# A change to a kernel

A Trainium2 kernel in raw Bass. Each change is traced through the code before it is run; then its result is given, and at the end why.

## The inputs

From the reference program:

~~~python
kernel_name = 'mk_sandwich_d1_jaxref_r4_61a4e9'
~~~

The reference program's inputs, by name, type and shape:

~~~text
L0_attn_x: float32 [8, 512, 256]
L0_attn_W_in: float32 [256, 1024]
L0_attn_b_in: float32 [1024]
L0_attn_conv_w: float32 [512, 1, 4]
L0_attn_conv_b: float32 [512]
L0_attn_W_bc: float32 [512, 1024]
L0_attn_b_bc: float32 [1024]
L0_attn_log_decay: float32 [512]
L0_attn_W_out: float32 [512, 256]
L0_attn_b_out: float32 [256]
L0_ffn_attention_mask: float32 [4, 1, 1024, 1024]
L0_ffn_position_ids: int32 [4, 1024]
L0_ffn_router_w: float32 [256, 1]
L0_ffn_router_b: float32 [1]
L0_ffn_wq: float32 [256, 256]
L0_ffn_wk: float32 [256, 256]
L0_ffn_wv: float32 [256, 256]
L0_ffn_wo: float32 [256, 256]
L0_ffn_w1: float32 [256, 1024]
L0_ffn_w2: float32 [1024, 256]
L0_ffn_ln1: float32 [256]
L0_ffn_ln2: float32 [256]
~~~

## The kernel

This version passes the check below. Parts that the changes do not touch are left out, as marked.

~~~python
from contextlib import ExitStack
import numpy as np
import concourse.bass as bass
from concourse import mybir
P = 128
NB, NT, D = 8, 512, 256
DI, TAPS = 512, 4
H, HD, F = 16, 16, 1024
NP_ROWS, S_TAB = 4, 1024
SLOTS = int(0.125 * NT)
KC = SLOTS - 1
TT = NT // P
KD, KI, KF = D // P, DI // P, F // P
PAIRS = NB // 2
# ... lines 15 to 24 left out
C_W, C_UNSEL, C_COS, C_SIN, C_MROW, C_OROW = D, D + 1, D + 2, D + 10, D + 18, D + 19
PAY = D + 20
TCW = PAY - C_COS
HALF = HD // 2
K_ID, K_TRI, K_IOTA, K_INV, K_MROW, K_OROW, K_HEAD, K_SEL = 0, 128, 640, 704, 712, 744, 776, 784
K_ALL = 785
# ... lines 31 to 53 left out
        self.sem, self.n, self.index = sem, len(events), {e: k + 1 for k, e in enumerate(events)}
    def at(self, rep, event=None):
        return rep * self.n + (self.index[event] if event is not None else self.n)
def began(rep):
    return not isinstance(rep, int) or rep >= 0
def build(nc, x, W_in, b_in, conv_w, conv_b, W_bc, b_bc, log_decay, W_out, b_out, mask, pos, router_w,
          router_b, wq, wk, wv, wo, w1, w2, ln1, ln2, consts, out):
    ctx = ExitStack()
    with ctx:
        def sb(name, shape, dt=F32):
            return ctx.enter_context(nc.sbuf_tensor(name, [P] + list(shape), dt))
        def semaphore(name):
            return ctx.enter_context(nc.semaphore(name))
        def signal(name, events):
            return Signal(semaphore(name), events)
        WinH, WinL = sb("WinH", [KD, 2 * DI], F32R), sb("WinL", [KD, 2 * DI], F32R)
        WbcH, WbcL = sb("WbcH", [KI, 2 * DI], F32R), sb("WbcL", [KI, 2 * DI], F32R)
        WoutH, WoutL = sb("WoutH", [KI, D], F32R), sb("WoutL", [KI, D], F32R)
        Wqkv, Wo = sb("Wqkv", [KD, 3 * D]), sb("Wo", [KD, D])
        W1, W2 = sb("W1", [KD, F]), sb("W2", [KF, D])
        K = sb("K", [K_ALL])
# ... lines 75 to 77 left out
        rw, bout, rb = sb("rw", [D]), sb("bout", [D]), sb("rb", [1])
        decay, hbin, vbias = sb("decay", [KI]), sb("hbin", [KI]), sb("vbias", [KI])
        tokc = sb("tokc", [NB, TT, TCW])
        X = sb("X", [2, TT, D])
        LNH, LNL = sb("LNH", [KD, NT], F32R), sb("LNL", [KD, NT], F32R)
        U = sb("U", [2, TAPS - 1 + NT])
        V = sb("V", [2, NT])
        S = sb("S", [2, NT])
        SH, SL = sb("SH", [KI, NT], F32R), sb("SL", [KI, NT], F32R)
        G = sb("G", [KI, NT])
        Y = sb("Y", [2, NT])
# ... lines 89 to 91 left out
        YH, YL = sb("YH", [KI, NT], F32R), sb("YL", [KI, NT], F32R)
        A = sb("A", [TT, D])
        HB = sb("HB", [TT, D])
        XR, junk = HB, HB[:, 0:2, :].rearrange("p i d -> p (i d)")
        pay = sb("pay", [2, TT, PAY])
        onehot = sb("onehot", [2, TT, SLOTS])
# ... lines 98 to 101 left out
        nge, tie, rank = sb("nge", [TT]), sb("tie", [TT]), sb("rank", [TT])
# ... lines 103 to 124 left out
        idx = sb("idx", [2], U32)
# ... lines 126 to 133 left out
        bank = [ctx.enter_context(nc.psum_tensor(f"bank{i}", [P, 512], F32)) for i in range(8)]
# ... lines 135 to 137 left out
        x_in, xr_in, out_stored, mask_in, scattered = (semaphore(n) for n in (
# ... lines 139 to 141 left out
        set_pool = signal("set_pool", ["wbc"])
# ... lines 143 to 145 left out
        T4, C4 = range(TT), range(KI)
# ... lines 147 to 153 left out
        u_out = signal("u_out", [f"{k}{c}" for c in C4 for k in "uv"])
        g_out = signal("g_out", [f"g{c}" for c in C4])
        conv = signal("conv", [f"{c}{j}" for c in C4 for j in range(TAPS - 1)])
        s_hi, s_lo = signal("s_hi", [f"{k}{c}" for c in C4 for k in ("", "r")]), signal("s_lo", [f"{c}" for c in C4])
        wbc = signal("wbc", [f"{k}{c}" for c in C4 for k in "bc"])
        b_out_ = signal("b_out", [f"{c}" for c in C4])
        ssm = signal("ssm", [f"{k}{c}" for c in C4 for k in ("scan", "c", "y")])
        y_hi, y_lo = signal("y_hi", [f"{c}" for c in C4]), signal("y_lo", [f"{c}" for c in C4])
        wout = signal("wout", [f"{i}" for i in T4])
        post = signal("post", [f"a{i}" for i in T4] + [f"{k}{i}" for k in ("as", "aa") for i in T4] + ["ave", "aneg"]
# ... lines 164 to 170 stand in the diff
        bpe = signal("slots_pe", ["gather", "hnT", "maskT", "qk", "v", "mask", "qkT", "s0", "s1", "at0", "at1", "pv",
                                  "oT", "wo", "hn2T", "w1a", "w1b", "w2"])
        bact = signal("slots_act", ["gs", "hnT", "hnTT0", "hnTT1", "v00", "v01", "v10", "v11", "ms", "qT", "exp", "at0", "oT", "hn2T",
                                    "ge0", "ge1"])
        bdve = signal("slots_dve", ["idx", "st", "ag", "ve", "hs", "ss", "ssve", "hn", "mt", "r1", "r2", "r3", "q1",
                                    "q2", "kb0", "kb1", "sc0", "sc1", "max", "sub", "at1", "rden", "on", "x1s",
                                    "ss2", "ss2ve", "hn2", "x2", "ws", "ho", "f", "fst", "fag", "fve", "fn", "os"])
        bpool = signal("slots_roots", ["h", "hn", "hn2", "f"])
        x_rows = x.rearrange("b (i p) d -> b p i d", p=P)
        out_rows = out.rearrange("b (i p) d -> b p i d", p=P)
# ... lines 181 to 195 stand in the diff
            for step in ROW:
                name, k = step
                if name in BEFORE:
                    if not first:
                        do(name, t - 1, 1 - q, k)
                elif name in NEXT:
                    if not last:
# ... lines 203 to 212 stand in the diff
            do("pre_n", 0, 0, 0)
            do("turn", 0, 0, 0)
# ... lines 215 to 227 stand in the diff
            return isinstance(t, int) and t == n
        @block.sync
        def _(sp):
            sp.dma_start(K[:, :], consts).then_inc(s_k, 16)
            sp.dma_start(X[:, 0], x_rows[0]).then_inc(x_in, 16)
            sp.dma_start(rawin, W_in.rearrange("(k p) n -> p k n", p=P)).then_inc(s_win, 16)
            for v, r, n in ((b_in, R_BIN, 8), (b_bc, R_BBC, 8), (conv_b, R_CB, 4), (log_decay, R_LD, 4),
                            (ln1, R_LN1, 2), (ln2, R_LN2, 2)):
                sp.dma_start(rows[r:r + n, :], v.rearrange("(r p) -> r p", p=P)).then_inc(s_vec, 16)
            sp.dma_start(posi[0:16, :], pos[:, 0:NT].rearrange("b (i p) -> b i p", p=P)).then_inc(s_vec, 16)
            sp.dma_start(convw[:, :, :], conv_w.rearrange("(c p) o j -> p c (o j)", p=P)).then_inc(s_vec, 16)
            sp.dma_start(rw[:, :], router_w.rearrange("d o -> o d").to_broadcast([P, D])).then_inc(s_vec, 16)
            sp.dma_start(bout[:, :], b_out.rearrange("(o d) -> o d", o=1).to_broadcast([P, D])).then_inc(s_vec, 16)
            sp.dma_start(rb[:, :], router_b.rearrange("(o d) -> o d", o=1).to_broadcast([P, 1])).then_inc(s_vec, 16)
            sp.dma_start(rawbc, W_bc.rearrange("(k p) n -> p k n", p=P)).then_inc(s_wbc, 16)
            sp.dma_start(rawout, W_out.rearrange("(k p) n -> p k n", p=P)).then_inc(s_wout, 16)
            sp.dma_start(X[:, 1], x_rows[1]).then_inc(x_in, 16)
            for j, w in enumerate((wq, wk, wv)):
                sp.dma_start(Wqkv[:, :, j * D:(j + 1) * D], w.rearrange("(k p) n -> p k n", p=P)).then_inc(s_wb, 16)
            sp.dma_start(Wo[:, :, :], wo.rearrange("(k p) n -> p k n", p=P)).then_inc(s_wb, 16)
            sp.dma_start(W1[:, :, :], w1.rearrange("(k p) n -> p k n", p=P)).then_inc(s_wb, 16)
            sp.dma_start(W2[:, :, :], w2.rearrange("(k p) n -> p k n", p=P)).then_inc(s_wb, 16)
            def residual(t):
                if began(t - 1):
                    sp.wait_ge(ranked.sem, ranked.at(t - 1))
                sp.dma_start(XR[:, :, :], x_rows[t]).then_inc(xr_in, 16)
            def next_x(t, q):
                if began(t - 2):
                    sp.wait_ge(turned.sem, turned.at(t - 2))
# ... lines 257 to 263 stand in the diff
            store(0)
            residual(1)
            with sp.Fori(1, PAIRS - 1) as p:
# ... lines 267 to 278 left out
            sp.wait_ge(out_stored, 16 * NB)
            sp.wait_ge(scattered, 16 * PAIRS)
        @block.tensor
        def _(pe):
            def split_product(o, wh, wl, ah, al, n_k, w_cols, a_cols, done, weights_move):
                n = 0
                for k in range(n_k):
                    for w, a in ((wh, ah), (wh, al), (wl, ah)):
                        ws, as_ = w[:, k, w_cols], a[:, k, a_cols]
                        l, r = (as_, ws) if weights_move else (ws, as_)
                        mm = pe.matmul(o, l, r, start=(n == 0), stop=(n == 3 * n_k - 1))
                        n += 1
                mm.then_inc(done, 1)
# ... lines 292 to 296 left out
            def turn(t, q, k):
                if k == 0:
# ... lines 299 to 301 left out
                    if not is_row(t, 1):
                        if began(t - 3):
                            pe.wait_ge(ranked.sem, ranked.at(t - 3, "tie3"))
                    if began(t - 1):
                        pe.wait_ge(ln_lo.sem, ln_lo.at(t - 1))
                else:
                    pe.wait_ge(ln_hi.sem, ln_hi.at(t, "k0"))
                    pe.wait_ge(ln_lo.sem, ln_lo.at(t, "k0"))
# ... lines 310 to 322 stand in the diff
                    elif j == 1 and began(t - 1):
                        pe.wait_ge(ssm.sem, ssm.at(t - 1, f"c{c + 2}"))
                elif j == 0:
                    pe.wait_ge(u_out.sem, u_out.at(t, f"v{c - 2}"))
                else:
                    pe.wait_ge(g_out.sem, g_out.at(t, f"g{c - 2}"))
# ... lines 329 to 368 stand in the diff
                if is_row(t, NB - 1) or is_row(t, NB - 2):
                    if began(t - 1):
                        pe.wait_ge(ranked.sem, ranked.at(t - 1))
                else:
                    pe.wait_ge(ln_lo.sem, ln_lo.at(t + 2))
                for i in T4:
                    pe.transpose(TURN[:, i * P:(i + 1) * P],
# ... lines 376 to 382 stand in the diff
                        mm = pe.matmul(B5[half_rows[q], 0:PAY], onehot[:, q, i, :], pay[:, q, i, :],
                                       start=(i == 0), stop=(i == TT - 1))
                mm.then_inc(bpe.sem, 1)
            def b2(r):
# ... lines 387 to 389 left out
                mm.then_inc(bpe.sem, 1)
# ... lines 391 to 393 left out
                mm.then_inc(bpe.sem, 1)
            def b3(r):
# ... lines 396 to 410 left out
            def b4(r):
# ... lines 412 to 415 left out
            def b5(r):
# ... lines 417 to 428 left out
            def b6(r):
# ... lines 430 to 435 left out
            def b7(r):
# ... lines 437 to 444 left out
                pe.wait_ge(bdve.sem, bdve.at(r, "on"))
# ... lines 446 to 448 left out
            def b9(r):
# ... lines 450 to 458 left out
            def b11(r):
                pe.wait_ge(bact.sem, bact.at(r, "hn2T"))
                for m in range(KF):
# ... lines 462 to 464 left out
                    if m % 4 == 3:
                        mm.then_inc(bpe.sem, 1)
            def b12(r):
# ... lines 468 to 470 left out
                mm.then_inc(bpe.sem, 1)
            B = [b1, b2, b3, b4, b5, b6, b7, b8, b9, b10, b11, b12]
            def do(name, t, q, k):
# ... lines 474 to 484 stand in the diff
                    B[k - 1](t)
            run_all(pe, do)
        @block.scalar
        def _(act):
            act.wait_ge(s_win, 16)
            act.copy(WinH[:, :, :], rawin).then_inc(set_act.sem, 1)
            flat = tokc[:, :, :, :].rearrange("p b i c -> p (b i) c")
            def setup_more():
                act.wait_ge(set_dve.sem, set_dve.at(0, "cols"))
                act.activation(decay[:, :], cols[:, R_LD:R_LD + KI], ACT.Exp).then_inc(set_act.sem, 1)
                act.mul(hbin[:, :], cols[:, R_BIN + KI:R_BIN + 2 * KI], 0.5).then_inc(set_act.sem, 1)
                act.wait_ge(s_wbc, 16)
                act.copy(WbcH[:, :, :], rawbc).then_inc(set_act.sem, 1)
                act.wait_ge(s_wout, 16)
                act.mul(WoutH[:, :, :], rawout, 0.5).then_inc(set_act.sem, 1)
            def trig():
                act.wait_ge(set_dve.sem, set_dve.at(0, "ang16"))
                act.activation(flat[:, :, HALF:2 * HALF], ang, ACT.Sin).then_inc(set_act.sem, 1)
                act.activation(flat[:, :, 0:HALF], red, ACT.Sin).then_inc(set_act.sem, 1)
# ... lines 504 to 510 left out
            def post_n(t):
                act.wait_ge(roots_post.sem, roots_post.at(t, "ma"))
                scale_tiles(1, lambda i: A[:, i, :], lambda i: A[:, i, :], scaled)
            def post_h(t, q):
                act.wait_ge(roots_post.sem, roots_post.at(t, "mx1"))
                scale_tiles(2, lambda i: HB[:, i, :], lambda i: pay[:, q, i, 0:D], scaled)
            def post_z(t):
                act.wait_ge(roots_post.sem, roots_post.at(t, "h"))
                act.wait_ge(scaled.sem, scaled.at(t, "h3"))
                act.wait_ge(post.sem, post.at(t, "w3"))
                for i in T4:
                    act.activation(A[:, i, :], HB[:, i, :], ACT.Copy, scale=rs[:, 3, i:i + 1]).then_inc(scaled.sem, 1)
            def turn(t, k):
                act.wait_ge(turned.sem, turned.at(t, f"t{k}"))
# ... lines 525 to 531 stand in the diff
                        act.wait_ge(s_hi.sem, s_hi.at(t - 1, f"r{c + 2}"))
                else:
# ... lines 534 to 542 stand in the diff
                if c >= 2:
                    act.wait_ge(s_lo.sem, s_lo.at(t, f"{c - 2}"))
                elif began(t - 1):
                    act.wait_ge(s_lo.sem, s_lo.at(t - 1, f"{c + 2}"))
                act.activation(S[:, c % 2, :], V[:, c % 2, :], ACT.Silu).then_inc(s_hi.sem, 1)
# ... lines 548 to 569 stand in the diff
                if began(t - 1):
                    act.wait_ge(wout.sem, wout.at(t - 1))
                act.copy(YH[:, c, :], Y[:, c % 2, :]).then_inc(y_hi.sem, 1)
            def b1(r):
                act.wait_ge(bpe.sem, bpe.at(r, "gather"))
                act.copy(GS, B5[:, 0:PAY]).then_inc(bact.sem, 1)
            def b2(r):
                act.wait_ge(bpe.sem, bpe.at(r, "hnT"))
                act.copy(HT, B6[:, 0:D].rearrange("p (k n) -> p k n", k=KD)).then_inc(bact.sem, 1)
                for k in range(KD):
                    act.copy(HTT[:, k, :, :].rearrange("p q (e n) -> p q e n", e=2),
                             B6[:, k * P:(k + 1) * P].rearrange("p (q n) -> p q n", q=2).unsqueeze(2)
                             .to_broadcast([P, 2, 2, SLOTS])).then_inc(bact.sem, 1)
            def b3(r):
                act.wait_ge(bpe.sem, bpe.at(r, "v"))
# ... lines 585 to 588 left out
                act.wait_ge(bpe.sem, bpe.at(r, "mask"))
                act.copy(MS, B7[:, 0:SLOTS]).then_inc(bact.sem, 1)
            def b4(r):
                act.wait_ge(bpe.sem, bpe.at(r, "qkT"))
                act.copy(QT, B5[:, 0:D].rearrange("p (k n) -> p k n", k=KD)).then_inc(bact.sem, 1)
            def b5(r):
# ... lines 595 to 597 left out
            def b6(r):
                act.wait_ge(bpe.sem, bpe.at(r, "at0"))
                act.copy(AT[:, 0:4, :], B6[:, :].rearrange("p (h n) -> p h n", h=4)).then_inc(bact.sem, 1)
            def b7(r):
                act.wait_ge(bpe.sem, bpe.at(r, "oT"))
                act.copy(HT, B6[:, 0:D].rearrange("p (k n) -> p k n", k=KD)).then_inc(bact.sem, 1)
            def b8(r):
                act.wait_ge(bpe.sem, bpe.at(r, "hn2T"))
                act.copy(HT, B6[:, 0:D].rearrange("p (k n) -> p k n", k=KD)).then_inc(bact.sem, 1)
            def b9(r):
                for g in range(2):
                    act.wait_ge(bpe.sem, bpe.at(r, "w1a" if g == 0 else "w1b"))
                    act.activation(GE[:, 4 * g:4 * g + 4, :], bank[6 + g][:, :].rearrange("p (h n) -> p h n", h=4),
                                   ACT.Gelu_apprx_tanh).then_inc(bact.sem, 1)
            AT_STEP = {1: b1, 2: b2, 3: b3, 4: b4, 5: b5, 6: b6, 8: b7, 10: b8, 11: b9}
            def do(name, t, q, k):
                if name == "turn":
                    turn(t, k)
# ... lines 616 to 626 stand in the diff
                    pre_n(t, q)
                elif name == "post_n":
                    post_n(t)
                elif name == "post_h":
                    post_h(t, q)
# ... lines 632 to 640 stand in the diff
        @block.gpsimd
        def _(pool):
            def root(which, sig, rep, event, done, root_event, mean=True):
                pool.wait_ge(sig.sem, sig.at(rep, event))
                pool.tensor_tensor(rs[:, which, :], ve[:, which, :], half[:, :], ALU.pow).then_inc(done.sem, 1)
                if mean:
                    pool.wait_ge(done.sem, done.at(rep, root_event))
                    pool.tensor_tensor(negr[:, which, :], neg[:, which, :], rs[:, which, :], ALU.mult).then_inc(done.sem, 1)
            def setup_pool():
                pool.wait_ge(set_act.sem, set_act.at(0, "wbc"))
                pool.tensor_tensor(WbcL[:, :, :], rawbc, WbcH[:, :, :].bitcast(F32), ALU.subtract).then_inc(set_pool.sem, 1)
            def slo(t, c):
                pool.wait_ge(s_hi.sem, s_hi.at(t, f"r{c}"))
                pool.tensor_tensor(SL[:, c, :], S[:, c % 2, :], SH[:, c, :].bitcast(F32), ALU.subtract).then_inc(s_lo.sem, 1)
            def ylo(t, c):
                pool.wait_ge(y_hi.sem, y_hi.at(t, f"{c}"))
                pool.tensor_tensor(YL[:, c, :], Y[:, c % 2, :], YH[:, c, :].bitcast(F32), ALU.subtract).then_inc(y_lo.sem, 1)
# ... lines 658 to 676 stand in the diff
                pool.tensor_tensor(brs[:, :], bve[:, :], bhalf, ALU.pow).then_inc(bpool.sem, 1)
            def b1(r):
                broot(r, "ve")
# ... lines 680 to 682 left out
            def b13(r):
                broot(r, "fve")
                pool.wait_ge(bdve.sem, bdve.at(r, "os"))
                pool.wait_ge(out_stored, (r * 2 + 1) * 16 + 16)
                pool.tensor_tensor(spare[:, 1:2], bhalf, bhalf, ALU.mult)
                pool.indirect_dma_start(out_flat, bass.IndirectOffsetOnAxis(ap=idx[:, 1:2], axis=0),
                                        OS, None).then_inc(scattered, 16)
                pool.wait_ge(scattered, r * 16 + 16)
            def do(name, t, q, k):
                if name == "pre_s":
                    root(0, pre, t, "neg", roots, "x")
                elif name == "turn" and k == 1 and is_row(t, 0):
                    setup_pool()
                elif name == "silu":
                    slo(t, k)
                elif name == "yhi":
                    ylo(t, k)
                elif name == "post_a":
                    post_a(t, q)
                elif name == "post_n":
                    post_n(t, q)
                elif name == "post_x":
                    root(2, post, t, "xneg", roots_post, "x1")
                    root(3, post, t, "hve", roots_post, "h", mean=False)
                elif name == "post_z":
                    post_z(t, q)
                elif name == "slots":
                    if k == 1:
                        pair[0] = t + 1
                        b1(t)
                    elif k == 9:
                        broot(t, "ss2ve")
                    elif k == 13:
                        b13(t)
# ... lines 717 to 719 left out
        def _(dve):
# ... lines 721 to 728 left out
            def setup_first():
# ... lines 730 to 736 left out
                setup(dve.tensor_tensor(vbias[:, :], vbias[:, :], cols[:, R_CB:R_CB + KI], ALU.add))
            def setup_more():
                dve.wait_ge(set_act.sem, set_act.at(0, "edecay"))
                setup(dve.tensor_scalar(decay[:, :], decay[:, :], 1.0, None, ALU.add))
                setup(dve.reciprocal(decay[:, :], decay[:, :]))
                dve.wait_ge(set_act.sem, set_act.at(0, "wout"))
                setup(dve.scalar_tensor_tensor(WoutL[:, :, :].rearrange("p k n -> p (k n)"),
                                               big[:, 6144:7168], 0.5,
# ... lines 745 to 751 stand in the diff
                pb = tpos[:, :].unsqueeze(2).to_broadcast([P, NB * TT, HALF])
                fb = K[:, K_INV:K_INV + HALF].unsqueeze(1).to_broadcast([P, NB * TT, HALF])
                setup(dve.tensor_tensor(ang, pb, fb, ALU.mult))
                for shift, dst in ((0.25, red), (0.0, ang)):
                    setup(dve.tensor_scalar(trn, ang, 1.0 / TWO_PI, shift, ALU.mult, ALU.add))
                    setup(dve.tensor_scalar(trn, trn, MAGIC, None, ALU.add))
                    setup(dve.tensor_scalar(trn, trn, MAGIC, None, ALU.subtract))
                    src = ang
                    for part in (PI_A, PI_B, PI_C, PI_D):
                        setup(dve.scalar_tensor_tensor(dst, trn, -part, src, ALU.mult, ALU.add))
                        src = dst
                setup(dve.tensor_scalar(red, red, float(np.pi / 2), None, ALU.add))
                setup(dve.tensor_copy(tokc[:, :, :, C_MROW - C_COS],
# ... lines 765 to 783 stand in the diff
                for i in T4:
                    dve.bn_aggr(mv[:, which, i, :], stats[:, which, i, :]).then_inc(sig.sem, 1)
                dve.wait_ge(sig.sem, sig.at(t, f"{tag[1]}3"))
                dve.tensor_scalar(ve[:, which, :], mv[:, which, :, 1], eps, None, ALU.add).then_inc(sig.sem, 1)
                dve.tensor_scalar(neg[:, which, :], mv[:, which, :, 0], -1.0, None, ALU.mult).then_inc(sig.sem, 1)
            def pre_s(t, q):
                dve.wait_ge(x_in, t * 16 + 16)
                statistics(0, pre, t, ("st", "ag"), lambda i: X[:, q, i, :], 1e-5, "ve")
            def turn(t, k):
                dve.wait_ge(ln_hi.sem, ln_hi.at(t, f"k{k}"))
                dve.tensor_tensor(LNL[:, k, :], TURN[:, :], LNH[:, k, :].bitcast(F32), ALU.subtract).then_inc(ln_lo.sem, 1)
            def convolve(t, c):
                for j in range(TAPS - 1):
                    if j == 0:
                        dve.wait_ge(u_out.sem, u_out.at(t, f"v{c}"))
                    else:
                        dve.wait_ge(conv.sem, conv.at(t, f"{c}{j - 1}"))
                    dve.scalar_tensor_tensor(V[:, c % 2, :], U[:, c % 2, j:j + NT], convw[:, c, j:j + 1],
                                             V[:, c % 2, :], ALU.mult, ALU.add).then_inc(conv.sem, 1)
            def scan(t, c):
# ... lines 804 to 820 stand in the diff
                    dve.wait_ge(out_stored, (t - 1) * 16 + 16)
# ... lines 822 to 834 stand in the diff
                dve.tensor_tensor(ve[:, 3, :], ve[:, 3, :], rs[:, 2, :], ALU.mult).then_inc(post.sem, 1)
                dve.wait_ge(post.sem, post.at(t, "v2"))
                dve.tensor_scalar(ve[:, 3, :], ve[:, 3, :], 1e-5, None, ALU.add).then_inc(post.sem, 1)
            def post_h(t, q):
                for i in T4:
                    dve.wait_ge(scaled.sem, scaled.at(t, f"h{i}"))
                    dve.tensor_tensor_reduce(out=A[:, i, :], in0=HB[:, i, :], in1=rw[:, :], scale=1.0, scalar=0.0,
# ... lines 842 to 852 stand in the diff
                                      accum_out=nge[:, i:i + 1]).then_inc(ranked.sem, 1)
                    dve.wait_ge(ranked.sem, ranked.at(t, f"nge{i}"))
# ... lines 855 to 867 stand in the diff
            def b1(r):
                dve.wait_ge(bact.sem, bact.at(r, "gs"))
                link(dve.tensor_copy(idx[:, :], GS[:, C_MROW:C_OROW + 1]), r, "idx")
# ... lines 871 to 887 left out
            def b2(r):
                dve.wait_ge(bpe.sem, bpe.at(r, "maskT"))
                link(dve.tensor_copy(MT, B7[:, :].rearrange("p (k n) -> p k n", k=TT)), r, "mt")
            def b3(r):
# ... lines 892 to 903 left out
            def b4(r):
# ... lines 905 to 912 left out
            def b5(r):
# ... lines 914 to 924 left out
            def b6(r):
                dve.wait_ge(bpe.sem, bpe.at(r, "at1"))
                dve.tensor_copy(AT[:, 4:8, :], B7[:, :].rearrange("p (h n) -> p h n", h=4)).then_inc(bdve.sem, 1)
            def b7(r):
# ... lines 929 to 933 left out
            def b9(r):
                dve.wait_ge(bpe.sem, bpe.at(r, "wo"))
                link(dve.tensor_tensor(X1S, B5[:, 0:D], HS, ALU.add), r, "x1s")
                rms(r, X1S, "ss2", "hn2")
            def b12(r):
                dve.wait_ge(bpe.sem, bpe.at(r, "w2"))
# ... lines 940 to 942 left out
                link(dve.scalar_tensor_tensor(FS, X1S, bws[:, 0:1], FS, ALU.mult, ALU.add), r, "f")
# ... lines 944 to 947 left out
                link(dve.tensor_scalar(bve[:, :], bmv[:, 1:2], 1e-5, None, ALU.add), r, "fve")
            def b13(r):
                dve.wait_ge(bpool.sem, bpool.at(r, "f"))
                link(dve.tensor_scalar(FS, FS, bmv[:, 0:1], brs[:, 0:1], ALU.subtract, ALU.mult), r, "fn")
                dve.tensor_tensor(OS, FS, GS[:, 0:D], ALU.add).then_inc(bdve.sem, 1)
            AT_STEP = {1: b1, 2: b2, 3: b3, 4: b4, 5: b5, 6: b6, 7: b7, 9: b9, 12: b12, 13: b13}
            pair = [None]
            def do(name, t, q, k):
                if name == "pre_s":
                    pre_s(t, q)
                    if is_row(t, 0):
# ... lines 959 to 981 stand in the diff
_INS = ["L0_attn_x", "L0_attn_W_in", "L0_attn_b_in", "L0_attn_conv_w", "L0_attn_conv_b", "L0_attn_W_bc",
        "L0_attn_b_bc", "L0_attn_log_decay", "L0_attn_W_out", "L0_attn_b_out", "L0_ffn_attention_mask",
# ... lines 984 to 997 left out
~~~

## The check

Each version is built for the chip and then run in the instruction-level simulator with its race detector on. The run must end, and the outputs must be finite and agree with the reference within bounds. A version can fail by a data race, a semaphore race, a deadlock, NaN or inf, wrong values, a read of memory that it has not written, or a refusal by the build. The simulator fills memory that was never written with NaN and refuses most reads of bytes that still belong to an earlier tile.

## Change 1, to the kernel above

~~~diff
--- before.py
+++ after.py
@@ -164,7 +164,7 @@
                       + [f"{k}{i}" for k in ("xs", "xg") for i in T4] + ["xve", "xneg"] + ["v1", "v2", "hve"]
                       + [f"w{i}" for i in T4] + ["wb"])
         scaled = signal("scaled", [f"{k}{i}" for k in "nhz" for i in T4])
-        x1_out = signal("x1_out", ["tokc", "x1", "out"])
+        x1_out = signal("x1_out", ["tokc"] + [f"{k}{i}" for k in ("x1", "out") for i in T4])
         wrow = signal("wrow", [f"{i}" for i in T4])
         ranked = signal("ranked", [f"{k}{i}" for i in T4 for k in ("nge", "tie")] + ["rank", "unsel"]
                         + [f"hot{i}" for i in T4])
@@ -181,15 +181,20 @@
         mask_rows = mask.rearrange("b o s (h c) -> (b o s h) c", c=NT)
         out_flat = out.rearrange("b n d -> (b n) d")
         block = ctx.enter_context(nc.Block())
+        def u_pair(c, q):
+            return (c + q) % 2
+        def out_pair(q):
+            return 1 - q
+        def b_pair(c, q):
+            return (c + 1 + q) % 2
         ROW = [("u", 0), ("g", 0), ("u", 1), ("g", 1), ("silu", 0), ("u", 2), ("g", 2), ("silu", 1), ("pre_s", 0),
                ("u", 3), ("g", 3), ("silu", 2), ("out_of", 0), ("silu", 3), ("pre_n", 0), ("post_a", 0),
-               ("b", 0), ("c", 0), ("turn", 0), ("post_n", 0), ("b", 1), ("yhi", 0), ("c", 1), ("turn", 1),
-               ("post_x", 0), ("b", 2), ("yhi", 1), ("c", 2), ("post_h", 0), ("b", 3), ("yhi", 2), ("post_z", 0),
-               ("c", 3), ("yhi", 3), ("spread", 0), ("rank", 0)]
-        GATHER_AFTER = ("rank", 0)
-        SLOT_STEPS = {("u", 1): (2,), ("g", 2): (3,), ("out_of", 0): (4,), ("b", 0): (5,),
-                      ("b", 1): (6,), ("c", 1): (7,), ("b", 2): (8,), ("c", 2): (9,), ("b", 3): (10,),
-                      ("c", 3): (11,), ("rank", 0): (12, 13)}
+               ("b", 0), ("post_n", 0), ("c", 0), ("turn", 0), ("b", 1), ("post_x", 0), ("yhi", 0), ("c", 1),
+               ("turn", 1), ("post_h", 0), ("b", 2), ("post_z", 0), ("spread", 0), ("yhi", 1), ("c", 2), ("rank", 0),
+               ("b", 3), ("yhi", 2), ("rank", 1), ("c", 3), ("yhi", 3)]
+        SLOT_STEPS = {1: {("g", 0): (1,), ("g", 2): (2,), ("out_of", 0): (3,), ("b", 0): (4,), ("b", 1): (5,),
+                          ("c", 1): (6,), ("b", 2): (7,), ("c", 2): (8,), ("b", 3): (9,), ("c", 3): (10,)},
+                      0: {("u", 1): (11,), ("g", 2): (12,), ("out_of", 0): (13,)}}
         NEXT = ("pre_s", "pre_n", "turn")
         BEFORE = ("out_of", "post_a", "post_n", "post_x", "post_h", "post_z", "spread", "rank")
         def run_row(do, t, q, r=None, first=False, last=False):
@@ -203,10 +208,8 @@
                         do(name, t + 1, 1 - q, k)
                 else:
                     do(name, t, q, k)
-                if r is not None and q == 0 and step == GATHER_AFTER:
-                    do("slots", r, 0, 1)
-                if r is not None and q == 1:
-                    for n in SLOT_STEPS.get(step, ()):
+                if r is not None:
+                    for n in SLOT_STEPS[q].get(step, ()):
                         do("slots", r, 0, n)
         def run_all(eng, do):
             do("pre_s", 0, 0, 0)
@@ -215,13 +218,17 @@
             do("turn", 0, 0, 1)
             run_row(do, 0, 0, first=True)
             run_row(do, 1, 1)
+            run_row(do, 2, 0)
             with eng.Fori(1, PAIRS - 1) as p:
-                run_row(do, p * 2, 0, r=p - 1)
                 run_row(do, p * 2 + 1, 1, r=p - 1)
-            run_row(do, NB - 2, 0, r=PAIRS - 2)
+                run_row(do, p * 2 + 2, 0, r=p - 1)
             run_row(do, NB - 1, 1, r=PAIRS - 2, last=True)
-            for name in BEFORE:
-                do(name, NB - 1, 1, 0)
+            for name, k in [("out_of", 0), ("slots", 11), ("post_a", 0), ("post_n", 0), ("slots", 12), ("post_x", 0),
+                            ("post_h", 0), ("spread", 0), ("slots", 13), ("post_z", 0), ("rank", 0), ("rank", 1)]:
+                if name == "slots":
+                    do(name, PAIRS - 2, 0, k)
+                else:
+                    do(name, NB - 1, 1, k)
             for n in range(1, 14):
                 do("slots", PAIRS - 1, 0, n)
         def is_row(t, n):
@@ -257,7 +264,7 @@
                 sp.wait_ge(pre.sem, pre.at(t - 1, "st0"))
                 sp.dma_start(X[:, q], x_rows[t]).then_inc(x_in, 16)
             def store(t):
-                sp.wait_ge(x1_out.sem, x1_out.at(t, "out"))
+                sp.wait_ge(x1_out.sem, x1_out.at(t))
                 sp.dma_start(out_rows[t], A[:, :, :]).then_inc(out_stored, 16)
             residual(0)
             next_x(2, 0)
@@ -310,13 +317,13 @@
                 for i in T4:
                     mm = pe.transpose(TURN[:, i * P:(i + 1) * P], X[:, q, i, k * P:(k + 1) * P], ident)
                 mm.then_inc(turned.sem, 1)
-            def into(t, c, j):
+            def into(t, q, c, j):
                 if c == 0 and j == 0:
                     pe.wait_ge(ln_hi.sem, ln_hi.at(t))
                     pe.wait_ge(ln_lo.sem, ln_lo.at(t))
                     if is_row(t, 0):
                         pe.wait_ge(set_dve.sem, set_dve.at(0, "win"))
-                b = 2 * (c % 2) + j
+                b = 2 * u_pair(c, q) + j
                 if c < 2:
                     if j == 0 and began(t - 1):
                         pe.wait_ge(b_out_.sem, b_out_.at(t - 1, f"{c + 2}"))
@@ -329,40 +336,38 @@
                 m = 4 * j + c
                 split_product(bank[b][:, :], WinH, WinL, LNH, LNL, KD, slice(m * P, (m + 1) * P),
                               slice(0, NT), win.sem, False)
-            def out_of(t):
+            def out_of(t, q):
                 pe.wait_ge(y_lo.sem, y_lo.at(t))
+                b = 2 * out_pair(q)
                 for i in T4:
                     if i % 2 == 0:
-                        if not is_row(t, NB - 1):
-                            if i == 0:
-                                pe.wait_ge(u_out.sem, u_out.at(t + 1, "v2"))
-                            else:
-                                pe.wait_ge(g_out.sem, g_out.at(t + 1, "g2"))
+                        if is_row(t, NB - 1):
+                            pe.wait_ge(ssm.sem, ssm.at(t, "c2"))
+                        elif i == 0:
+                            pe.wait_ge(u_out.sem, u_out.at(t + 1, "v2"))
                         else:
-                            pe.wait_ge(ssm.sem, ssm.at(t, "c3"))
-                            pe.wait_ge(b_out_.sem, b_out_.at(t))
-                    split_product(bank[i // 2][:, (i % 2) * D:(i % 2 + 1) * D], WoutH, WoutL, YH, YL, KI,
+                            pe.wait_ge(g_out.sem, g_out.at(t + 1, "g2"))
+                    split_product(bank[b + i // 2][:, (i % 2) * D:(i % 2 + 1) * D], WoutH, WoutL, YH, YL, KI,
                                   slice(0, D), slice(i * P, (i + 1) * P), wout.sem, True)
-            def bc(t, c, j):
+            def bc(t, q, c, j):
                 if c == 0 and j == 0:
                     pe.wait_ge(s_hi.sem, s_hi.at(t))
                     pe.wait_ge(s_lo.sem, s_lo.at(t))
                     if is_row(t, 0):
                         pe.wait_ge(set_pool.sem, set_pool.at(0, "wbc"))
-                b = 2 * (c % 2) + j
-                if c == 0 and not is_row(t, 0):
+                if c == 0 and j == 0:
+                    pe.wait_ge(u_out.sem, u_out.at(t, "v3"))
+                elif c == 0:
+                    pe.wait_ge(g_out.sem, g_out.at(t, "g3"))
+                elif c == 1:
                     if began(t - 1):
                         pe.wait_ge(post.sem, post.at(t - 1, "a3" if j else "a1"))
-                elif c < 2 and j == 0:
-                    pe.wait_ge(u_out.sem, u_out.at(t, f"v{2 + c}"))
-                elif c < 2:
-                    pe.wait_ge(g_out.sem, g_out.at(t, f"g{2 + c}"))
                 elif j == 0:
                     pe.wait_ge(b_out_.sem, b_out_.at(t, f"{c - 2}"))
                 else:
                     pe.wait_ge(ssm.sem, ssm.at(t, f"c{c - 2}"))
                 m = 4 * j + c
-                split_product(bank[b][:, :], WbcH, WbcL, SH, SL, KI, slice(m * P, (m + 1) * P),
+                split_product(bank[2 * b_pair(c, q) + j][:, :], WbcH, WbcL, SH, SL, KI, slice(m * P, (m + 1) * P),
                               slice(0, NT), wbc.sem, False)
             def spread(t, q):
                 pe.wait_ge(post.sem, post.at(t, "wb"))
@@ -376,7 +381,7 @@
                                  pay[:, q, i, C_W:C_W + 1].to_broadcast([P, P]), ident).then_inc(wrow.sem, 1)
             half_rows = [slice(0, 64), slice(64, 128)]
             def b1(r):
-                pe.wait_ge(x1_out.sem, x1_out.at(r * 2 + 1, "x1"))
+                pe.wait_ge(x1_out.sem, x1_out.at(r * 2 + 1, "x13"))
                 pe.wait_ge(ranked.sem, ranked.at(r * 2 + 1))
                 for q in range(2):
                     for i in T4:
@@ -474,11 +479,11 @@
                 if name == "turn":
                     turn(t, q, k)
                 elif name in "ug":
-                    into(t, k, "ug".index(name))
+                    into(t, q, k, "ug".index(name))
                 elif name == "out_of":
-                    out_of(t)
+                    out_of(t, q)
                 elif name in "bc":
-                    bc(t, k, "bc".index(name))
+                    bc(t, q, k, "bc".index(name))
                 elif name == "spread":
                     spread(t, q)
                 elif name == "slots" and k <= len(B):
@@ -525,7 +530,7 @@
                 if began(t - 1):
                     act.wait_ge(win.sem, win.at(t - 1))
                 act.copy(LNH[:, k, :], TURN[:, :]).then_inc(ln_hi.sem, 1)
-            def u(t, c):
+            def u(t, q, c):
                 act.wait_ge(win.sem, win.at(t, f"u{c}"))
                 if c < 2:
                     if began(t - 1):
@@ -534,9 +539,9 @@
                     act.wait_ge(s_hi.sem, s_hi.at(t, f"r{c - 2}"))
                 if is_row(t, 0) and c == 0:
                     act.wait_ge(set_dve.sem, set_dve.at(0, "vbias"))
-                act.activation(U[:, c % 2, TAPS - 1:], bank[2 * (c % 2)][:, :], ACT.Identity,
+                act.activation(U[:, c % 2, TAPS - 1:], bank[2 * u_pair(c, q)][:, :], ACT.Identity,
                                bias=cols[:, R_BIN + c:R_BIN + c + 1]).then_inc(u_out.sem, 1)
-                act.activation(V[:, c % 2, :], bank[2 * (c % 2)][:, :], ACT.Identity, bias=vbias[:, c:c + 1],
+                act.activation(V[:, c % 2, :], bank[2 * u_pair(c, q)][:, :], ACT.Identity, bias=vbias[:, c:c + 1],
                                scale=convw[:, c, TAPS - 1:TAPS]).then_inc(u_out.sem, 1)
             def silu(t, c):
                 act.wait_ge(conv.sem, conv.at(t, f"{c}2"))
@@ -548,22 +553,22 @@
                 if began(t - 1):
                     act.wait_ge(wbc.sem, wbc.at(t - 1))
                 act.activation(SH[:, c, :], V[:, c % 2, :], ACT.Silu).then_inc(s_hi.sem, 1)
-            def gate(t, c):
+            def gate(t, q, c):
                 act.wait_ge(win.sem, win.at(t, f"g{c}"))
                 if is_row(t, 0) and c == 0:
                     act.wait_ge(set_act.sem, set_act.at(0, "hbin"))
                 if began(t - 1):
                     act.wait_ge(ssm.sem, ssm.at(t - 1, f"y{c}"))
-                act.activation(G[:, c, :], bank[2 * (c % 2) + 1][:, :], ACT.Tanh, bias=hbin[:, c:c + 1],
+                act.activation(G[:, c, :], bank[2 * u_pair(c, q) + 1][:, :], ACT.Tanh, bias=hbin[:, c:c + 1],
                                scale=0.5).then_inc(g_out.sem, 1)
-            def bout_(t, c):
+            def bout_(t, q, c):
                 act.wait_ge(wbc.sem, wbc.at(t, f"b{c}"))
                 if c >= 2:
                     act.wait_ge(y_lo.sem, y_lo.at(t, f"{c - 2}"))
                 else:
                     if began(t - 1):
                         act.wait_ge(y_lo.sem, y_lo.at(t - 1, f"{c + 2}"))
-                act.activation(Y[:, c % 2, :], bank[2 * (c % 2)][:, :], ACT.Identity,
+                act.activation(Y[:, c % 2, :], bank[2 * b_pair(c, q)][:, :], ACT.Identity,
                                bias=cols[:, R_BBC + c:R_BBC + c + 1]).then_inc(b_out_.sem, 1)
             def yhi(t, c):
                 act.wait_ge(ssm.sem, ssm.at(t, f"y{c}"))
@@ -616,11 +621,9 @@
                     if is_row(t, 0) and k == 1:
                         setup_more()
                 elif name == "u":
-                    u(t, k)
+                    u(t, q, k)
                 elif name == "g":
-                    gate(t, k)
-                    if is_row(t, 0) and k == 3:
-                        trig()
+                    gate(t, q, k)
                 elif name == "silu":
                     silu(t, k)
                 elif name == "pre_n":
@@ -632,9 +635,11 @@
                 elif name == "post_z":
                     post_z(t)
                 elif name == "b":
-                    bout_(t, k)
+                    bout_(t, q, k)
                 elif name == "yhi":
                     yhi(t, k)
+                    if is_row(t, 0) and k == 3:
+                        trig()
                 elif name == "slots" and k in AT_STEP:
                     AT_STEP[k](t)
             run_all(act, do)
@@ -658,19 +663,21 @@
             def post_a(t, q):
                 if q == 0 and not is_row(t, 0):
                     if began((t // 2 if isinstance(t, int) else pair[0]) - 1):
-                        pool.wait_ge(bpe.sem, bpe.at((t // 2 if isinstance(t, int) else pair[0]) - 1, "mask"))
+                        pool.wait_ge(bpe.sem, bpe.at((t // 2 if isinstance(t, int) else pair[0]) - 1, "gather"))
                 if is_row(t, 0):
                     pool.wait_ge(set_act.sem, set_act.at(0, "cos"))
                     pool.wait_ge(set_dve.sem, set_dve.at(0, "rows"))
                 pool.tensor_copy(pay[:, q, :, C_COS:PAY], tokc[:, t, :, :]).then_inc(x1_out.sem, 1)
                 root(1, post, t, "aneg", roots_post, "a")
             def post_n(t, q):
-                pool.wait_ge(scaled.sem, scaled.at(t, "n3"))
                 pool.wait_ge(xr_in, t * 16 + 16)
-                pool.tensor_tensor(pay[:, q, :, 0:D], A[:, :, :], XR[:, :, :], ALU.add).then_inc(x1_out.sem, 1)
+                for i in T4:
+                    pool.wait_ge(scaled.sem, scaled.at(t, f"n{i}"))
+                    pool.tensor_tensor(pay[:, q, i, 0:D], A[:, i, :], XR[:, i, :], ALU.add).then_inc(x1_out.sem, 1)
             def post_z(t, q):
-                pool.wait_ge(scaled.sem, scaled.at(t, "z3"))
-                pool.tensor_tensor(A[:, :, :], A[:, :, :], pay[:, q, :, 0:D], ALU.add).then_inc(x1_out.sem, 1)
+                for i in T4:
+                    pool.wait_ge(scaled.sem, scaled.at(t, f"z{i}"))
+                    pool.tensor_tensor(A[:, i, :], A[:, i, :], pay[:, q, i, 0:D], ALU.add).then_inc(x1_out.sem, 1)
             pair = [None]
             def broot(r, event):
                 pool.wait_ge(bdve.sem, bdve.at(r, event))
@@ -745,7 +752,6 @@
                                                WoutH[:, :, :].rearrange("p k n -> p (k n)").bitcast(F32),
                                                ALU.mult, ALU.subtract))
             def setup_tokens():
-                dve.wait_ge(set_pool.sem, set_pool.at(0))
                 last_row = tpos[:, (NP_ROWS - 1) * TT:NP_ROWS * TT].unsqueeze(1)
                 rest = tpos[:, NP_ROWS * TT:].rearrange("p (b i) -> p b i", i=TT)
                 setup(dve.tensor_copy(rest, last_row.to_broadcast([P, NB - NP_ROWS, TT])))
@@ -765,19 +771,23 @@
                                       K[:, K_MROW:K_MROW + NB * TT].rearrange("p (b i) -> p b i", i=TT)))
                 setup(dve.tensor_copy(tokc[:, :, :, C_OROW - C_COS],
                                       K[:, K_OROW:K_OROW + NB * TT].rearrange("p (b i) -> p b i", i=TT)))
+            def setup_slots():
                 dve.wait_ge(s_wb, 16 * 6)
                 for k in range(KD):
                     setup(dve.tensor_scalar(Wqkv[:, k, :], Wqkv[:, k, :], cols[:, R_LN1 + k:R_LN1 + k + 1], None, ALU.mult))
                 for k in range(KD):
                     setup(dve.tensor_scalar(W1[:, k, :], W1[:, k, :], cols[:, R_LN2 + k:R_LN2 + k + 1], None, ALU.mult))
+                dve.wait_ge(set_pool.sem, set_pool.at(0))
                 setup(dve.memset(VB, 0.0))
                 setup(dve.memset(VB[0:64, :, :, HD:HD + 1], 1.0))
                 setup(dve.memset(VB[64:128, :, :, VW + HD:VW + HD + 1], 1.0))
                 setup(dve.memset(SC, 0.0))
             def carry():
                 dve.memset(spare[:, 0:1], 0.0)
-            def statistics(which, sig, t, tag, src, eps, name):
+            def statistics(which, sig, t, tag, src, eps, name, x1=False):
                 for i in T4:
+                    if x1:
+                        dve.wait_ge(x1_out.sem, x1_out.at(t, f"x1{i}"))
                     dve.bn_stats(stats[:, which, i, :], src(i)).then_inc(sig.sem, 1)
                 dve.wait_ge(sig.sem, sig.at(t, f"{tag[0]}3"))
                 carry()
@@ -804,17 +814,17 @@
                 dve.wait_ge(b_out_.sem, b_out_.at(t, f"{c}"))
                 dve.tensor_tensor_scan(Y[:, c % 2, :], decay[:, c:c + 1].to_broadcast([P, NT]), Y[:, c % 2, :], 0.0,
                                        ALU.mult, ALU.add).then_inc(ssm.sem, 1)
-            def c_and_gate(t, c):
+            def c_and_gate(t, q, c):
                 dve.wait_ge(wbc.sem, wbc.at(t, f"c{c}"))
                 dve.wait_ge(ssm.sem, ssm.at(t, f"scan{c}"))
-                dve.scalar_tensor_tensor(Y[:, c % 2, :], bank[2 * (c % 2) + 1][:, :],
+                dve.scalar_tensor_tensor(Y[:, c % 2, :], bank[2 * b_pair(c, q) + 1][:, :],
                                          cols[:, R_BBC + KI + c:R_BBC + KI + c + 1], Y[:, c % 2, :],
                                          ALU.add, ALU.mult).then_inc(ssm.sem, 1)
                 dve.wait_ge(g_out.sem, g_out.at(t, f"g{c}"))
                 dve.wait_ge(ssm.sem, ssm.at(t, f"c{c}"))
                 dve.scalar_tensor_tensor(Y[:, c % 2, :], G[:, c, :], 1.0, Y[:, c % 2, :],
                                          ALU.add, ALU.mult).then_inc(ssm.sem, 1)
-            def post_a(t):
+            def post_a(t, q):
                 if is_row(t, 0):
                     dve.wait_ge(set_act.sem, set_act.at(0, "cos"))
                 if began(t - 1):
@@ -822,13 +832,12 @@
                 for i in T4:
                     if i % 2 == 0:
                         dve.wait_ge(wout.sem, wout.at(t, f"{i + 1}"))
-                    dve.tensor_tensor(A[:, i, :], bank[i // 2][:, (i % 2) * D:(i % 2 + 1) * D], bout[:, :],
+                    dve.tensor_tensor(A[:, i, :], bank[2 * out_pair(q) + i // 2][:, (i % 2) * D:(i % 2 + 1) * D], bout[:, :],
                                       ALU.add).then_inc(post.sem, 1)
                 dve.wait_ge(post.sem, post.at(t, "a3"))
                 statistics(1, post, t, ("as", "aa"), lambda i: A[:, i, :], 1e-5, "ave")
             def post_x(t, q):
-                dve.wait_ge(x1_out.sem, x1_out.at(t, "x1"))
-                statistics(2, post, t, ("xs", "xg"), lambda i: pay[:, q, i, 0:D], 1e-5, "xve")
+                statistics(2, post, t, ("xs", "xg"), lambda i: pay[:, q, i, 0:D], 1e-5, "xve", x1=True)
                 dve.wait_ge(roots_post.sem, roots_post.at(t, "x1"))
                 dve.tensor_tensor(ve[:, 3, :], mv[:, 2, :, 1], rs[:, 2, :], ALU.mult).then_inc(post.sem, 1)
                 dve.wait_ge(post.sem, post.at(t, "v1"))
@@ -842,11 +851,12 @@
                                              op0=ALU.mult, op1=ALU.add, accum_out=rank[:, i:i + 1]).then_inc(post.sem, 1)
                 dve.wait_ge(post.sem, post.at(t, "w3"))
                 dve.tensor_scalar(pay[:, q, :, C_W], rank[:, :], rb[:, 0:1], None, ALU.add).then_inc(post.sem, 1)
-            def rank_(t, q):
+            def rank_(t, q, half_):
                 w = lambda i: pay[:, q, i, C_W:C_W + 1]
-                dve.wait_ge(wrow.sem, wrow.at(t))
-                dve.wait_ge(scaled.sem, scaled.at(t))
-                for i in T4:
+                if half_ == 0:
+                    dve.wait_ge(wrow.sem, wrow.at(t))
+                    dve.wait_ge(scaled.sem, scaled.at(t))
+                for i in (2 * half_, 2 * half_ + 1):
                     if i:
                         dve.wait_ge(ranked.sem, ranked.at(t, f"tie{i - 1}"))
                     dve.tensor_scalar(junk[:, :], TURN[:, :], w(i), None, ALU.is_ge, ALU.add,
@@ -855,13 +865,14 @@
                     n = NT - P * i
                     dve.scalar_tensor_tensor(junk[:, 0:n], TURN[:, P * i:NT], w(i), K[:, K_TRI:K_TRI + n],
                                              ALU.is_equal, ALU.mult, accum_out=tie[:, i:i + 1]).then_inc(ranked.sem, 1)
-                dve.wait_ge(ranked.sem, ranked.at(t, "tie3"))
-                dve.tensor_tensor(rank[:, :], nge[:, :], tie[:, :], ALU.subtract).then_inc(ranked.sem, 1)
-                dve.tensor_scalar(pay[:, q, :, C_UNSEL], nge[:, :], float(KC), None, ALU.is_gt).then_inc(ranked.sem, 1)
-                dve.wait_ge(ranked.sem, ranked.at(t, "rank"))
-                for i in T4:
-                    dve.tensor_scalar(onehot[:, q, i, :], K[:, K_IOTA:K_IOTA + SLOTS], rank[:, i:i + 1], None,
-                                      ALU.is_equal).then_inc(ranked.sem, 1)
+                if half_ == 1:
+                    dve.wait_ge(ranked.sem, ranked.at(t, "tie3"))
+                    dve.tensor_tensor(rank[:, :], nge[:, :], tie[:, :], ALU.subtract).then_inc(ranked.sem, 1)
+                    dve.tensor_scalar(pay[:, q, :, C_UNSEL], nge[:, :], float(KC), None, ALU.is_gt).then_inc(ranked.sem, 1)
+                    dve.wait_ge(ranked.sem, ranked.at(t, "rank"))
+                    for i in T4:
+                        dve.tensor_scalar(onehot[:, q, i, :], K[:, K_IOTA:K_IOTA + SLOTS], rank[:, i:i + 1], None,
+                                          ALU.is_equal).then_inc(ranked.sem, 1)
             def link(ins, r, event):
                 ins.then_inc(bdve.sem, 1)
                 dve.wait_ge(bdve.sem, bdve.at(r, event))
@@ -959,23 +970,26 @@
                         setup_first()
                 elif name == "turn":
                     turn(t, k)
+                    if is_row(t, 1) and k == 1:
+                        setup_tokens()
                 elif name == "u":
                     convolve(t, k)
                     if is_row(t, 0) and k == 3:
                         setup_more()
-                        setup_tokens()
                 elif name == "b":
+                    if is_row(t, 1) and k == 0:
+                        setup_slots()
                     scan(t, k)
                 elif name == "c":
-                    c_and_gate(t, k)
+                    c_and_gate(t, q, k)
                 elif name == "post_a":
-                    post_a(t)
+                    post_a(t, q)
                 elif name == "post_x":
                     post_x(t, q)
                 elif name == "post_h":
                     post_h(t, q)
                 elif name == "rank":
-                    rank_(t, q)
+                    rank_(t, q, k)
                 elif name == "slots" and k in AT_STEP:
                     AT_STEP[k](t)
             run_all(dve, do)
~~~

### Trace

1. The diff in order.
 - `x1_out` grows from 3 to 9 events per row.
 - `u_pair`, `out_pair` and `b_pair` choose banks 0-3 by row parity.
 - `ROW` is reordered, with `rank` in two halves. `SLOT_STEPS` is split: steps 1-10 in odd rows, 11-13 in the next even row.
 - `run_all` peels rows 0, 1, 2 and 7, and the tail interleaves slots 11, 12, 13 of pair 2.
 - `store` waits for all of `x1_out`.
 - PE `into`, `out_of` and `bc` get new banks, and `out_of` and `bc` new waits. `b1` waits on `x13`.
 - ACT `u`, `gate` and `bout_` get new banks, and `trig` moves to `yhi` 3.
 - Pool `post_a` waits on "gather" instead of "mask". `post_n` and `post_z` go per tile.
 - DVE `setup_tokens` loses its `set_pool` wait and splits off `setup_slots`. Statistics wait per tile, `rank_` is halved, and set-up calls move.

2. Do the PSUM pairs collide in an even row? With q=0, u0 and u2 use pair 0, u1 and u3 pair 1. `out_of` of the previous row has q=1, so pair 0, after `v2` and `g2`. b0/c0 use pair 1 after `v3` and `g3`. b1/c1 use pair 0 after `a1` (bank 0, tiles 0 and 1) and `a3` (bank 1). b2/c2 use pair 1 after b_out 0 and `c0`; b3/c3 use pair 0 after b_out 1 and `c1`.

3. The next odd row has u0 on pair 1, waiting b_out 2 and `c2`, which are b2/c2's readers. Its u1 on pair 0 waits b_out 3 and `c3`, which are b3/c3's readers. Its `out_of` takes pair 1, where u2 sits. In row 0, b1 has no `began` wait, but PE has already waited for `v3` and `g3`, later in their signals than `v2` and `g2`. For row 7, `out_of` takes pair 0, which held b2/c2, and waits `c2`; that scan had waited b_out 2. The banks hold.

4. TURN: is it overwritten while read? `turn(t+1)` in row t waits `tie3` of t-2, ranked in row t-1. `spread(t-1)` waits `ln_lo.at(t+1)`, and `turn` 1 precedes `spread` in `ROW`. Row 6 is now symbolic, but it spreads row 5 and waits `ln_lo(7)`, which row 6 produces. `spread(6)` is called with an integer in row 7 and takes the `ranked.at(5)` wait.

5. Event counts: the pool issues `tokc`, four x1, four out per row, as listed. `post_n` waits `n0..n3` and `post_z` waits `z0..z3`. DVE's split rank emits nge0, tie0, ..., tie3, rank, unsel, hot0..3 in the listed order. All match.

6. Does "gather" instead of "mask" expose `pay` or `onehot`? At p=1, row 3, pool slot 1 sets `pair[0]=p`. `post_a(2,0)` then waits gather of pair 0, the visible matmul that reads `pay`. Row 7 gives 6//2-1=2, also right. `onehot` is rewritten in `rank_` half 1, after DVE `b6` at `("c", 1)` waited `"at1"`, later than "mask" in the same signal. MATMULs finish in program order, as the Trainium skill's TensorE page states, so `onehot` is free.

7. `setup_tokens` no longer waits for `set_pool`; the aliases of `ang`, `red` and `trn` are left out. If they lie over `rawbc`, is the pool's read finished? The call comes at `turn` 1 of row 1, in row 0 after c0. DVE c0 waited `wbc` c0, whose PE product waited `set_pool.at(0, "wbc")`. The order survives. `trig` in row 0 comes after the issue of `ang16`, and `post_a(0)` is in row 1, so no cycle forms.

8. `idx` across pairs: DVE `b1(r)` writes `idx[:, :]`, while pool `b13(r-1)` reads `idx[:, 1:2]` in `indirect_dma_start`, complete only at `pool.wait_ge(scattered, r * 16 + 16)`. What orders the later write after that read? The write follows `gs(r)`, then PE "gather", which waits `x1_out.at(r * 2 + 1, "x13")` and `ranked.at(r * 2 + 1)`.

9. Middle trip, p=1: row 4 runs slots 13 for pair 0 at `out_of`, before `post_a(3)` and `post_n(3)`. The pool waits scattered >= 16, then emits x13 of row 3. Gather of pair 1 in row 5 waits that x13. Ordered. The p=2 trip does the same for pair 1 with scattered >= 32 and row 5.

10. Tail: the pool order is slots 11, `post_a(7)`, `post_n(7)`, slots 12, `post_x(7)`, slots 13 of pair 2, `post_z(7)`. So x13 of row 7 is emitted before the scatter of pair 2 is issued. The x13 wait no longer carries scattered >= 48.

11. Does `ranked.at(7)` carry it instead? `rank_` half 0 waits `wrow.at(7)` and `scaled.at(7)`. `wrow` comes from PE `spread(7)`, which waits post `wb` and ranked 6. The scaled `z` events come from ACT `post_z(7)`, which waits roots_post "h", `h3` and `w3`. Root "h" is made in pool `post_x(7)`, before slots 13. Nothing there follows the scatter.

12. DVE's own `b13(2)` waits only bpool "f", which the pool's `broot(r, "fve")` raises before the DMA. DVE `post_a(7)` waits `out_stored`, another semaphore. ACT `b1(3)` waits only "gather", and PE `b1(3)` only the two waits of step 8. Pool `post_z(7)`, behind the scatter, feeds `store(7)`, for which DVE does not wait before `b1(3)`.

13. So DVE's `tensor_copy(idx...)` for pair 3 has no ordering against the pair 2 scatter's read of `idx`. The rank work in between only makes an overlap unlikely in time. Before the change, slots 13 of pair 2 stood in row 7 and `post_n(7)` came after it, which supplied the order.

14. Other buffers at the tail: `OS` is rewritten in `b13(3)` after "f" of pair 3, which the pool produces after its scattered wait. The pair 2 scatter waits out_stored 96, covering rows 4 and 5; pair 3 waits 128. `A` tiles in pool `post_z` follow each `z`, and `store` waits all nine events.

15. Weighing: banks, counts and loop order close. One pair of accesses on `idx`, write in DVE `b1(3)` against the read of the pair 2 scatter, is unordered by every printed wait. A detector that follows semaphores should report it as a data race; one that needs overlap in time could miss it, and the values would then be right. The forecast is a data race.

Verdict before the run: it fails with a data race (chance of passing: 22 in 100).

### Result

The version failed with a data race.

~~~text
RaceCondition: Single-core race (core 0)
WRITE(idx) without proper synchronization with prior op READ(idx) that updates scattered to 48, but this WRITE only waited on scattered >= 32.
Prior Instruction I-3452 :  PL DMACopy out=[dt.float32@out_0_dram_set:[[256, 4096], [1, 256]]] in=[dt.float32@big_set+2580:[[7168, 128], [1, 256]], dt.uint32@idx_set+1:[[2, 128], [1, 1]], R[Pool_last_index_3450]] queue=qPoolDynamic mode=Copy oob_is_err=True cce_op=AluOpType.bypass single_packet=False ant_dge_precooked=False  update:S[scattered]+=16
Current Instruction I-5017 : DVE TensorCopy wait:S[slots_act]>=49 out=[dt.uint32@idx_set:[[2, 128], [1, 2]]] in=[dt.float32@big_set+274:[[7168, 128], [1, 2]]]  update:S[slots_dve]++1
~~~

## Trying a fix

Steps 8 to 13 found it: I-5017 is DVE `b1(3)` writing `idx`, and I-3452 is the pair 2 scatter raising `scattered` to 48. The inherited wait stops at 32. DVE needs its own wait for `r * 16`, which keeps the new tail order.

~~~diff
--- before.py
+++ after.py
@@ -879,4 +879,5 @@
             def b1(r):
                 dve.wait_ge(bact.sem, bact.at(r, "gs"))
+                dve.wait_ge(scattered, r * 16)
                 link(dve.tensor_copy(idx[:, :], GS[:, C_MROW:C_OROW + 1]), r, "idx")
                 dve.bn_stats(bst[:, :], GS[:, 0:D]).then_inc(bdve.sem, 1)
~~~

For pair 3 the wait is `scattered` at 48, after the pair 2 scatter has read `idx` and `OS`; pair 0 waits for 0. DVE has already issued "os" of the earlier pair, so no cycle forms, and Pool's own wait orders successive scatter increments. Later DVE slot writes are covered too. The remaining risk is another fault in the reordered tail or in left-out aliases, which looks small. Chance of passing: 88 in 100.

The patched version passed the check.

The run confirms that an own wait in DVE `b1` orders the `idx` write after the earlier scatter; the patched version was not run on a chip. It cures the fault and keeps the reordered tail. In the loop the wait repeats an order that already held. It gives up only the freedom of DVE's pair 3 slot work to start before the pair 2 scatter has completed. Placing the same wait before PE's "gather" would be another mend.

## Why change 1 failed

The deciding rule, from the message and the Trainium skill's DMA page, is that an engine's later work is ordered after a DMA by the DMA's full completion count, reached by its own wait or through another engine's. Before the change that count reached DVE through the pool's program order: `post_n(7)` came after slots 13 of pair 2, so PE's wait on row 7 brought it along.

On a chip the order is missing too. The rank work in between makes a late read unlikely; damage is not run.

The trace in hindsight. The forecast was right. Steps 10 and 11 decided it, and they hold: neither wait of PE `b1(3)` follows the pair 2 scatter. Step 9's bound for pair 1 is the one in the message.

One statement in step 12 is too strong: `b13(2)` "waits only bpool "f""; its `link` call also waits on `bdve` at "fn". That wait is on DVE's own increment, so it brings no order with the scatter.

Step 7 rests on left-out aliases and events. Step 13's "unlikely in time" is an estimate, not run. The result settles step 15's doubt: the detector follows semaphore order and reported the pair. The patched version passed with that order supplied on DVE.

To carry over. When a step ending in a DMA completion wait moves on its queue, check for each engine that later rewrites the DMA's operands, index tile included, that it waits for the completion itself or for at least one increment that still follows that wait, in the peeled tail as well as in the loop.
